# Transformer layer with cross-attention, rotary self-attention and top-two mixture-of-experts feed-forward

A Trainium2 kernel in raw Bass, and a series of changes to it. Each change is traced through the code, then its result is given.

One block per engine holds the program: the sync engine loads weights, context and experts, and the other four run the attention stages as a software pipeline over `TT` = 8 token tiles. A router tail then places tokens in expert slots, and a loop of two halves, each of four experts and `NT` = 44 weight tiles, runs the feed-forward. For each weight tile the scalar, vector and gpsimd engines split raw weights into high and low parts, the tensor engine runs `up` into PSUM banks 0 to 5, Gelu and a product follow, and `down` accumulates in banks 6 and 7. Rings of `RW` = 4 weight slots and `RH` = 3 hidden slots are guarded by semaphores that start at 1, so that `done(half_, n)` names tile `n` finished and `wait_freed` names a slot released.

## The inputs

The reference program's inputs, by name, type and shape:

~~~text
x: float32 [32, 32, 256]
ctx_1024: float32 [32, 257, 256]
mask_1x1xSxS2_ik1: int32 [1, 1, 32, 257]
L0_xattn_Wq: float32 [256, 256]
L0_xattn_bq: float32 [256]
L0_xattn_Wk: float32 [256, 256]
L0_xattn_bk: float32 [256]
L0_xattn_Wv: float32 [256, 256]
L0_xattn_bv: float32 [256]
L0_xattn_Wo: float32 [256, 256]
L0_xattn_bo: float32 [256]
L0_attn_W_Q: float32 [256, 256]
L0_attn_W_K: float32 [256, 256]
L0_attn_W_V: float32 [256, 256]
L0_attn_W_O: float32 [256, 256]
L0_ffn_router_w: float32 [256, 8]
L0_ffn_w0_kernel: float32 [8, 256, 1368]
L0_ffn_w1_kernel: float32 [8, 256, 1368]
L0_ffn_wo_kernel: float32 [8, 1368, 256]
~~~

## The kernel

This version passes the check below. Parts that the changes do not touch are left out, as marked.

~~~python
from contextlib import ExitStack
import concourse.bass as bass
from concourse import mybir
F32 = mybir.dt.float32
F32R = mybir.dt.float32r
I32 = mybir.dt.int32
ALU = mybir.AluOpType
ACT = mybir.ActivationFunctionType
X = mybir.AxisListType.X
P = 128
B, S, D = 32, 32, 256
SC = 257
NH, DH = 16, 16
KH = D // P
BT = P // S
TT = B // BT
HG = P // S
G = NH // HG
E, CAP = 8, 32
HF = 1368
HT = -(-HF // P)
SL = TT * CAP
WF = 3
SP_ = SL // P
EPS = 1e-5
RW, RH = 4, 3
EQ = 4
NT = EQ * HT
MASKED = -1e20
NC_ = 128 + 128 + 16 + 8 + 8 + 32 + 4 + 8 + 8 + 256
# ... lines 31 to 36 left out
    angle = (p % S).astype(np.float32)[:, None] * freq
    cos, sin = np.cos(angle), np.sin(angle)
    causal = np.where(np.arange(S)[None, :] <= (p % S)[:, None], 0.0, -1e30)
    block = (p % 64)[:, None] // DH == np.arange(HG)
    expert = np.broadcast_to(np.arange(E) - E, (P, E))
    first_slot = np.broadcast_to(CAP * np.arange(E), (P, E))
    slot = np.broadcast_to(np.arange(E * CAP), (P, E * CAP))
    parts = [ident, before, np.repeat(cos, 2, 1), sin, -sin, causal, block, expert, first_slot, slot]
    table = np.concatenate([np.asarray(t, np.float32) for t in parts], 1)
    assert table.shape == (P, NC_)
    return table
def build(nc, x, ctx_in, mask, weights, xbq, xbk, xbv, xbo, router, w0, w1, wo, table, out):
    with ExitStack() as stack:
        program(nc, stack, x, ctx_in, mask, weights, xbq, xbk, xbv, xbo, router, w0, w1, wo, table, out)
def program(nc, stack, x, ctx_in, mask, weights, xbq, xbk, xbv, xbo, router, w0, w1, wo, table, out):
    def sb(name, shape, dt=F32, scope=stack):
        return scope.enter_context(nc.sbuf_tensor(name, shape, dt))
    def f(ap):
        return ap.bitcast(F32)
    tab = sb("tab", [P, NC_])
    at = [0]
    def column(n):
        at[0] += n
        return tab[:, at[0] - n:at[0]]
    ident, before = column(P), column(P)
    cos16, sin8, nsin8 = column(DH), column(DH // 2), column(DH // 2)
    causal, block, expert_no, first_slot, slot_no = column(S), column(HG), column(E), column(E), column(E * CAP)
    ones = sb("ones", [P, P])
    half = sb("half", [P, TT])
    WT_hi = sb("WT_hi", [P, 8, KH, D], F32R)
    WT_lo = sb("WT_lo", [P, 8, KH, D], F32R)
    x_sb = sb("x_sb", [P, TT, D])
    stat_all = sb("stat_all", [P, TT, NH, 2])
    crossed = ExitStack()
    O_all = sb("O_all", [P, TT, D], scope=crossed)
    VL_all = sb("VL_all", [P, TT, D], scope=crossed)
    crossed.close()
    y_hi, y_lo = sb("y_hi", [P, TT, D], F32R), sb("y_lo", [P, TT, D], F32R)
    bias_col = sb("bias_col", [P, 3 * KH])
    bq_col, bk_col, bv_col = (bias_col[:, KH * i:KH * i + KH] for i in range(3))
    bo_row = sb("bo_row", [P, D])
    router_sb = sb("router_sb", [P, KH, E])
    C_all = sb("C_all", [P, TT, E * CAP])
    XT_hi = sb("XT_hi", [P, KH, E, SL], F32R)
    XT_lo = sb("XT_lo", [P, KH, E, SL], F32R)
    early = ExitStack()
    mask_i = sb("mask_i", [P, SC], I32, early)
    mask_add = sb("mask_add", [P, SC], scope=early)
    QT = sb("QT", [P, KH, TT * P], scope=early)
    KLT = sb("KLT", [P, KH, B], scope=early)
    ctx_raw = sb("ctx_raw", [P, 4, KH, D], scope=early)
    prep = ExitStack()
    bias_raw = sb("bias_raw", [3 * KH, P], scope=prep)
    xn = sb("xn", [P, TT, D], scope=prep)
    bn = sb("bn", [P, TT, 6], scope=prep)
    mv = sb("mv", [P, TT, 2], scope=prep)
    rstd = sb("rstd", [P, TT], scope=prep)
# ... lines 94 to 102 left out
    KT = sb("KT", [P, 2, KH, SC + 1], scope=early)
    V = sb("V", [P, 4, 2, D], scope=early)
# ... lines 105 to 108 left out
    PT = sb("PT", [P, 2, 2, G, P], scope=early)
# ... lines 110 to 144 left out
    CT = sb("CT", [P, TT, 2, P])
# ... lines 146 to 149 left out
    Y = sb("Y", [P, TT, 2, D])
    fin = sb("fin", [P, 4, D])
    bank = stack.enter_context(nc.psum_tensor("bank", [P, 8, 512], F32))
    bk = [bank[:, i, :] for i in range(8)]
    names = """const_in x_in bias_in bo_in last_in w_made w_hi w_lo router_in mask_in xbo_done
# ... lines 155 to 163 left out
        r_x_made r_x_kept diag_zero
        split_act split_dve split_pool h_made gelu_done h_done hhi_done hlo_done y_made
        y_read_act y_read_dve ct_made ct_read comb_made fin_done out_done hi2 turns_ve turns_po""".split()
    sm = {n: stack.enter_context(nc.semaphore(n)) for n in names}
    w_in = [stack.enter_context(nc.semaphore(f"w_in{i}")) for i in range(8)]
    ctx_in_sem = [stack.enter_context(nc.semaphore(f"ctx_in{i}")) for i in range(4)]
    CH = [(0, 4), (4, 8), (8, HT)]
    raw_in = [stack.enter_context(nc.semaphore(f"raw_in{i}")) for i in range(len(CH))]
    def width(t):
        return min(P, HF - t * P)
# ... lines 174 to 185 left out
    NS = len(slots)
    RAW_DMAS = [3, 3, 4]
    def split_ready(eng, e, t):
        for c, (t0, t1) in enumerate(CH):
            if t == t0:
                eng.wait_ge(raw_in[c], 16 * RAW_DMAS[c] * (e + 1))
    def exists(n, count):
        return not isinstance(n, int) or 0 <= n < count
    def beyond(n, least):
        return not isinstance(n, int) or n >= least
    def one(n):
        return slice(n, n + 1) if isinstance(n, int) else bass.ds(n, 1)
    def tile_of(array, t):
        return array[:, one(t), :].rearrange("p a n -> p (a n)")
    def halves(ap):
        return ap.rearrange("p (k n) -> p k n", k=KH)
    def front(t):
        return bk[1] if isinstance(t, int) and t == TT - 1 else bk[2]
    def back(t):
        return bk[5] if isinstance(t, int) and t == TT - 1 else bk[6]
    def values_of(t):
        return Vs[:, int(isinstance(t, int) and t == TT - 1)]
    BATCHES = [(0, TT - 2), (TT - 2, TT)]
    def late_weights(j, u):
        return {0: (3, 4), 1: (5, 6), 2: (7,)}.get(u, ()) if isinstance(j, int) and j == 0 else ()
    def pipeline(step):
        def run(eng):
            for j in range(3):
                step(j)
            with eng.Fori(3, TT - 1) as j:
                step(j)
            step(TT - 1)
        return run
    def wait_freed(eng, name, half_, n, ring):
        eng.wait_ge(sm[name], NT * half_ + max(n - ring + 1, 0) + 1)
    def done(half_, n):
        return NT * half_ + n + 2
    block_ = stack.enter_context(nc.Block())
    @block_.sync
    def _(sp):
        def load_weight(i):
            sp.dma_start(w_raw[:, i, :, :], weights[i].rearrange("(o p) n -> p o n", p=P)).then_inc(w_in[i], 16)
        sp.dma_start(tab[:, :], table).then_inc(sm["const_in"], 16)
        for i in range(WF):
            load_weight(i)
        sp.dma_start(last_raw[:, :], ctx_in[:, SC - 1, :]).then_inc(sm["last_in"], 16)
        for i, vec in enumerate((xbq, xbk, xbv)):
            sp.dma_start(bias_raw[KH * i:KH * i + KH, :], vec.rearrange("(k p) -> k p", p=P)).then_inc(sm["bias_in"], 16)
        sp.dma_start(x_sb[:, :, :], x.rearrange("(j b) s d -> (b s) j d", b=BT)).then_inc(sm["x_in"], 16)
        sp.dma_start(bo_row[:, :], xbo.rearrange("(a n) -> a n", a=1).broadcast_to([P, D])).then_inc(sm["bo_in"], 16)
        for h in range(HG):
            sp.dma_start(mask_i[h * S:(h + 1) * S, :], mask[0, 0]).then_inc(sm["mask_in"], 16)
        def load_ctx(j, first):
            for u in range(4):
                b = 4 * j + u
                if not first:
                    sp.wait_ge(sm["ctx_turned"], b - 3)
                src = ctx_in[bass.ds(b, 1), 0:2 * P, :] if not isinstance(b, int) else ctx_in[b:b + 1, 0:2 * P, :]
                sp.dma_start(ctx_raw[:, u, :, :], src.rearrange("a (t p) d -> p (a t) d", p=P)).then_inc(ctx_in_sem[u], 16)
        load_ctx(0, True)
        for i in range(WF, 8):
            load_weight(i)
        sp.dma_start(router_sb[:, :, :], router.rearrange("(k p) e -> p k e", p=P)).then_inc(sm["router_in"], 16)
        with sp.Fori(1, TT) as j:
            load_ctx(j, False)
        def load_expert(e, first):
            for c, (t0, t1) in enumerate(CH):
                if not first:
                    for s in ("split_act", "split_dve", "split_pool"):
                        sp.wait_ge(sm[s], HT * (e - 1) + t1 + 1)
                a, z = t0 * P, min(t1 * P, HF)
                for n, w in enumerate((w0, w1)):
                    src = w[bass.ds(e, 1), :, a:z] if not first else w[e:e + 1, :, a:z]
                    sp.dma_start(raw01[:, n, :, a:z], src.rearrange("a (k p) n -> p (a k) n", p=P)).then_inc(raw_in[c], 16)
                full = z // P * P
                src = wo[bass.ds(e, 1), a:full, :] if not first else wo[e:e + 1, a:full, :]
                sp.dma_start(raw2[:, t0:full // P, :], src.rearrange("a (t p) n -> p (a t) n", p=P)).then_inc(raw_in[c], 16)
                if full < z:
                    src = wo[bass.ds(e, 1), full:z, :] if not first else wo[e:e + 1, full:z, :]
                    sp.dma_start(raw2[0:z - full, HT - 1, :], src.rearrange("a p n -> p (a n)")).then_inc(raw_in[c], 16)
        sp.wait_ge(sm["o_read"], B)
        sp.wait_ge(sm["stats_moved"], B)
        load_expert(0, True)
        with sp.Fori(1, E) as e:
            load_expert(e, False)
        sp.wait_ge(raw_in[0], 16 * RAW_DMAS[0] * E)
        sp.sem_inc(raw_in[0], 16 * RAW_DMAS[0])
        out_v = out.rearrange("(j b) s d -> (b s) j d", b=BT)
        for j in range(TT):
            sp.wait_ge(sm["fin_done"], j + 1)
            sp.dma_start(out_v[:, j, :], fin[:, j % 4, :]).then_inc(sm["out_done"], 16)
        sp.wait_ge(sm["out_done"], 16 * TT)
    @block_.tensor
    def _(pe):
        pe.wait_ge(sm["const_in"], 16)
        for n, (kind, i) in enumerate(slots):
            dst = bk[n % 8]
            free_slot(pe, n)
            if kind == "bias":
                pe.wait_ge(sm["bias_in"], 48)
                last = pe.transpose(dst[:, 0:3 * KH], bias_raw[:, :], ident[0:3 * KH, 0:3 * KH])
            elif kind == "w":
                pe.wait_ge(w_in[i], 16)
                for k in range(KH):
                    for o in range(KH):
                        last = pe.transpose(dst[:, k * D + o * P:k * D + (o + 1) * P],
                                            w_raw[:, i, o, k * P:(k + 1) * P], ident)
            elif kind == "xT":
                pe.wait_ge(sm["ln1_done"], 2 * i + 2)
                for k in range(KH):
                    for j in range(2):
                        last = pe.transpose(dst[:, k * D + j * P:k * D + (j + 1) * P],
                                            xn[:, 2 * i + j, k * P:(k + 1) * P], ident)
            elif kind == "q":
                t, n0 = i // 2, i % 2 * 512
# ... lines 301 to 411 left out
        def turn_weight(i):
            pe.wait_ge(w_in[i], 16)
            if i >= WF + 2:
                pe.wait_ge(sm["w_lo"], i - WF - 1)
            for k in range(KH):
                for o in range(KH):
                    last = pe.transpose(bk[(2, 6)[(i - WF) % 2]][:, k * D + o * P:k * D + (o + 1) * P],
                                        w_raw[:, i, o, k * P:(k + 1) * P], ident)
            last.then_inc(sm["w_made"], 1)
# ... lines 421 to 469 left out
        def scores(t, gp, gh):
            if not exists(t, TT):
                return
            if (gp, gh) == (0, 0):
                pe.wait_ge(sm["b_kT"], t + 1)
                pe.wait_ge(sm["b_qT"], t + 1)
            elif (gp, gh) == (1, 0):
                pe.wait_ge(sm["b_s0_made"], t + 1)
            for b in range(BT):
                at_ = ((gp * 2 + gh) * BT + b) * S
                last = pe.matmul(front(t)[:, at_:at_ + S], qTb[64 * gp:64 * gp + 64, gh, b, :, :],
                                 kT[64 * gp:64 * gp + 64, gh, b * S:(b + 1) * S], start=True, stop=True)
            if gh == 1:
                last.then_inc(sm[("b_s0_made", "b_s_made")[gp]], 1)
# ... lines 484 to 490 left out
        def self_outputs(t, g):
            if not exists(t, TT):
                return
            if g == 0:
                pe.wait_ge(sm["b_pT_act"], t + 1)
                pe.wait_ge(sm["b_pT_dve"], t + 1)
            for h in range(HG):
                c = (g * HG + h) * (DH + 1)
                last = pe.matmul(back(t)[:, c:c + DH + 1], PTd[:, g, h, :, :], values_of(t)[:, g * HG + h, :], start=True, stop=True)
            if g == G - 1:
                last.then_inc(sm["b_o_made"], 1)
# ... lines 502 to 557 left out
                elif u == 2:
                    project_cross(j - 1)
                elif u == 3:
                    project_self(j - 1, False)
                    turn_self(j - 2)
                keys(b + 1, (u + 1) % 4)
                if u == 0:
                    turn_router(j - 3)
                elif u == 1:
                    scores(j - 2, 1, 0)
                elif u == 2:
                    self_outputs(j - 2, 0)
                turn_probs(b - 1, (u - 1) % 4, 0)
                if u == 2:
                    self_outputs(j - 2, 1)
                turn_probs(b - 1, (u - 1) % 4, 1)
                if u == 1:
                    scores(j - 2, 1, 1)
                elif u == 2:
                    self_outputs(j - 2, 2)
                values(b + 1, (u + 1) % 4)
                if u == 0:
                    scores(j - 2, 0, 0)
                elif u == 2:
                    self_outputs(j - 2, 3)
                for i in late_weights(j, u):
                    turn_weight(i)
        pipeline(step)(pe)
        pe.sem_inc(sm["h_made"], 1)
        def positions(k):
            t0, t1 = BATCHES[k]
            n = (t1 - t0) * E
            pe.wait_ge(sm["r_chosen"], k + 1)
            pe.matmul(bk[0][:, 0:2 * n], before, chosen[:, :, t0:t1, :], start=True, stop=True)
            pe.matmul(bk[0][:, 2 * n:3 * n], ones[:, :], chosen[:, 0, t0:t1, :], start=True, stop=True)\
              .then_inc(sm["r_pos_made"], 1)
        def dispatch(t):
            pe.wait_ge(sm["c_kept"], t + 1)
            pe.wait_ge(sm["r_disp"], t + 1)
            if t >= 1:
                pe.wait_ge(sm["r_x_kept"], t)
            for i, src in enumerate((y_hi, y_lo)):
                for m in range(KH):
                    last = pe.matmul(bk[3 + i][:, m * D:(m + 1) * D], src[:, t, m * P:(m + 1) * P], disp[:, t % 2, :],
                                     start=True, stop=True)
            last.then_inc(sm["r_x_made"], 1)
        def turn_weights_of(i):
            if i >= 1:
                pe.wait_ge(sm["ct_read"], i)
            for q in range(4):
                t, k = 2 * i + q // 2, q % 2
                last = pe.transpose(bk[7][:, q * P:(q + 1) * P], C_all[:, t, k * P:(k + 1) * P], ident)
            last.then_inc(sm["ct_made"], 1)
        y_, z = TT - 2, TT - 1
        turn_probs(B - 1, (B - 1) % 4, 0)
        project_self(y_, True)
        project_out(y_ - 1)
        turn_probs(B - 1, (B - 1) % 4, 1)
        outputs(B - 2, (B - 2) % 4)
        turn_qk(y_)
        outputs(B - 1, (B - 1) % 4)
        turn_router(y_ - 1)
        scores(y_, 0, 0)
        scores(y_, 0, 1)
        turn_cross(z)
        scores(y_, 1, 0)
        project_cross(z)
        scores(y_, 1, 1)
        logits(y_ - 1)
        turn_norm(z)
        project_self(z, False)
        turn_self_probs(y_)
        project_self(z, True)
        turn_qk(z)
        self_outputs(y_, 0)
        self_outputs(y_, 1)
        scores(z, 0, 0)
        positions(0)
        scores(z, 0, 1)
        scores(z, 1, 0)
        scores(z, 1, 1)
        self_outputs(y_, 2)
        self_outputs(y_, 3)
        turn_self(y_)
        dispatch(0)
        turn_self_probs(z)
        project_out(y_)
        dispatch(1)
        for g in range(G):
            self_outputs(z, g)
        turn_router(y_)
        turn_self(z)
        logits(y_)
        dispatch(2)
        project_out(z)
        dispatch(3)
        turn_router(z)
        logits(z)
        dispatch(4)
        turn_weights_of(0)
        turn_weights_of(1)
        dispatch(5)
        turn_weights_of(2)
        positions(1)
        dispatch(y_)
        dispatch(z)
        turn_weights_of(3)
        pe.wait_ge(sm["r_x_kept"], TT)
        pe.wait_ge(sm["ct_read"], 4)
        def up(half_, n):
            if n >= NT:
                return
            e, t = EQ * half_ + n // HT, n % HT
            w = width(t)
            pe.wait_ge(sm["split_act"], done(half_, n))
            pe.wait_ge(sm["split_dve"], done(half_, n))
            wait_freed(pe, "h_done", half_, n, RH)
            for i in range(2):
                for k in range(KH):
                    last = product3(pe, bk[3 * i + n % RH][0:w, 0:SL], W01_hi[:, n % RW, i, k, 0:w],
                                    W01_lo[:, n % RW, i, k, 0:w], XT_hi[:, k, one(e), :], XT_lo[:, k, one(e), :],
                                    k == 0, k == KH - 1)
            last.then_inc(sm["h_made"], 1)
        def down(half_, n):
            q, t = n // HT, n % HT
            w = width(t)
            pe.wait_ge(sm["hhi_done"], done(half_, n))
            pe.wait_ge(sm["hlo_done"], done(half_, n))
            pe.wait_ge(sm["split_pool"], done(half_, n))
            if t == 0:
                for by in ("y_read_act", "y_read_dve"):
                    pe.wait_ge(sm[by], EQ * half_ + max(q - 1, 0) + 1)
            for h in range(SP_):
                last = product3(pe, bk[6 + q % 2][:, h * D:(h + 1) * D], hid_hi[0:w, n % RW, h * P:(h + 1) * P],
                                hid_lo[0:w, n % RW, h * P:(h + 1) * P], W2_hi[0:w, n % RW, :], W2_lo[0:w, n % RW, :],
                                t == 0 and h == 0, t == HT - 1 and h == SP_ - 1)
            last.then_inc(sm["y_made"], 1)
        pe.sem_inc(sm["y_made"], 1)
        with pe.Fori(0, E // EQ) as half_:
            up(half_, 0)
            up(half_, 1)
            for n in range(NT):
                up(half_, n + 2)
                down(half_, n)
        pe.wait_ge(sm["y_read_dve"], E + 1)
        pe.wait_ge(sm["y_read_act"], E + 1)
        for t in range(TT):
            for k in range(2):
                last = pe.matmul(bk[t][:, 0:D], CT[:, t, k, :], Y[:, t, k, :], start=k == 0, stop=k == 1)
            last.then_inc(sm["comb_made"], 1)
    @block_.scalar
    def _(ac):
        for n, (kind, i) in enumerate(slots):
            src = bk[n % 8]
            ac.wait_ge(sm["first_made"], n + 1)
            if kind == "bias":
                last = ac.activation(bias_col[:, :], src[:, 0:3 * KH], ACT.Copy)
            elif kind == "w":
                last = ac.activation(WT_hi[:, i, :, :], src.rearrange("p (k n) -> p k n", k=KH), ACT.Copy)
            elif kind == "xT":
                last = ac.activation(xnT_hi[:, :, i * D:(i + 1) * D], src.rearrange("p (k n) -> p k n", k=KH), ACT.Copy)
            elif kind == "q":
                t, n0 = i // 2, i % 2 * 512
                last = ac.activation(QT[:, t, n0:n0 + 512], src, ACT.Identity, bias=bq_col[:, t:t + 1])
            elif kind == "lastT":
                last = ac.activation(lastT_hi[:, :, :, :].rearrange("p k b s -> p (k b) s"),
# ... lines 724 to 796 left out
        def split_self(t):
            keep(t, "b_oT_made", O2T_hi[:, :, :], halves(back(t)[:, 0:D]), "b_oT_hi")
# ... lines 799 to 854 left out
        pipeline(step)(ac)
        def split(half_, n):
            if n >= NT:
                return
            e, t = EQ * half_ + n // HT, n % HT
            w = width(t)
            split_ready(ac, e, t)
            wait_freed(ac, "h_made", half_, n, RW)
            ac.activation(W01_hi[:, n % RW, :, :, 0:w].rearrange("p i k n -> p (i k) n"),
                          raw01[:, :, :, t * P:t * P + w].rearrange("p i k n -> p (i k) n"), ACT.Copy)\
              .then_inc(sm["split_act"], 1)
        def keep_expert(half_, q):
            ac.wait_ge(sm["y_made"], done(half_, HT * q + HT - 1))
            for g in range(2):
                dst = Y[q * CAP:(q + 1) * CAP, g::4, one(half_), :].rearrange("p h a n -> p (h a) n")
                last = ac.activation(dst, halves(bk[6 + q % 2][g * CAP:(g + 1) * CAP, :]), ACT.Copy)
            last.then_inc(sm["y_read_act"], 1)
        ac.sem_inc(sm["split_act"], 1)
        ac.sem_inc(sm["gelu_done"], 1)
        ac.sem_inc(sm["hhi_done"], 1)
        ac.sem_inc(sm["y_read_act"], 1)
        def router_exp(k):
            t0, t1 = BATCHES[k]
            ac.wait_ge(sm["r_shifted"], k + 1)
            ac.activation(eq_[:, t0:t1, :], rest[:, t0:t1, :], ACT.Exp).then_inc(sm["r_exp"], 1)
        def keep_inputs(t):
            ac.wait_ge(sm["r_x_made"], t + 1)
            for i, dst in enumerate((XT_hi, XT_lo)):
                last = ac.activation(dst[:, :, :, t * CAP:(t + 1) * CAP],
                                     bk[3 + i].rearrange("p (k e c) -> p k e c", k=KH, e=E), ACT.Copy)
            last.then_inc(sm["r_x_kept"], 1)
        def keep_weights_of(i):
            ac.wait_ge(sm["ct_made"], i + 1)
            ac.activation(CT[:, 2 * i:2 * i + 2, :, :], bk[7].rearrange("p (t k n) -> p t k n", t=2, k=2), ACT.Copy)\
              .then_inc(sm["ct_read"], 1)
        y_, z = TT - 2, TT - 1
        keep_probs(B - 1, (B - 1) % 4)
        keep_self_values(y_)
        keep_self_keys(y_)
        keep_router(y_ - 1)
        split_cross(z)
        keep_logits(y_ - 1)
        split_norm(z)
        self_exp(y_)
        router_exp(0)
        spread_probs(y_)
        keep_self_values(z)
        keep_self_keys(z)
        self_exp(z)
        split_self(y_)
        keep_inputs(0)
        spread_probs(z)
        keep_inputs(1)
        keep_router(y_)
        split_self(z)
        keep_logits(y_)
        keep_inputs(2)
        keep_inputs(3)
        keep_router(z)
        keep_logits(z)
        keep_inputs(4)
        keep_weights_of(0)
        keep_weights_of(1)
        router_exp(1)
        for n in range(3):
            split(0, n)
        keep_inputs(5)
        keep_weights_of(2)
        keep_inputs(y_)
        keep_inputs(z)
        keep_weights_of(3)
        with ac.Fori(0, E // EQ) as half_:
            for n in range(NT):
                w = width(n % HT)
                ac.wait_ge(sm["h_made"], done(half_, n))
                wait_freed(ac, "h_done", half_, n, RH)
                ac.activation(act[0:w, n % RH, :], bk[n % RH][0:w, 0:SL], ACT.Gelu_apprx_tanh).then_inc(sm["gelu_done"], 1)
                split(half_, n + 3)
                ac.wait_ge(sm["h_done"], done(half_, n))
                wait_freed(ac, "y_made", half_, n, RW)
                ac.activation(hid_hi[0:w, n % RW, :], hid[0:w, n % RH, :], ACT.Copy).then_inc(sm["hhi_done"], 1)
                if n % HT == 2 and n > HT:
                    keep_expert(half_, n // HT - 1)
            split(half_ + 1, 0)
            keep_expert(half_, EQ - 1)
            split(half_ + 1, 1)
            split(half_ + 1, 2)
    @block_.vector
    def _(ve):
        ve.memset(ones[:, :], 1.0)
        ve.memset(half[:, :], -0.5).then_inc(sm["ones_set"], 1)
        def low(n, kind, i):
            ve.wait_ge(sm["first_act"], n + 1)
            src = bk[n % 8]
            if kind == "w":
                hi, lo = WT_hi[:, i, :, :], WT_lo[:, i, :, :]
            elif kind == "xT":
                hi, lo = xnT_hi[:, :, i * D:(i + 1) * D], xnT_lo[:, :, i * D:(i + 1) * D]
            if kind == "lastT":
                hi, lo = (z[:, :, :, :].rearrange("p k b s -> p (k b) s") for z in (lastT_hi, lastT_lo))
                src = src[:, 0:KH * B].unsqueeze(2).broadcast_to([P, KH * B, S])
            else:
                src = halves(src)
            ve.tensor_tensor(lo, src, f(hi), ALU.subtract).then_inc(sm["first_dve"], 1)
        for n, (kind, i) in enumerate(slots):
            if kind in ("w", "lastT"):
                low(n, kind, i)
        ve.wait_ge(sm["x_in"], 16)
        for j in range(TT):
            ve.bn_stats(bn[:, j, :], x_sb[:, j, :]).then_inc(sm["ln1_stats"], 1)
        ve.wait_ge(sm["ln1_stats"], TT)
        for j in range(TT):
            ve.bn_aggr(mv[:, j, :], bn[:, j, :]).then_inc(sm["ln1_stats"], 1)
        ve.wait_ge(sm["ln1_stats"], 2 * TT)
        ve.tensor_scalar(mv[:, :, 1], mv[:, :, 1], EPS, None, ALU.add).then_inc(sm["ln1_var"], 1)
# ... lines 970 to 990 left out
        def maxima(b, r, pair):
# ... lines 992 to 994 left out
            for q in range(2):
                g = 2 * pair + q
                if beyond(b, 2):
                    ve.wait_ge(sm["p_ready"], 4 * b - 7 + g)
                ve.sem_inc(sm["turns_ve"], 1)
                ve.tensor_tensor_reduce(Sc[:, r % 2, g, 0:SC], bk[3 + q][:, 0:SC], mask_add[:, :], -0.25, 3e38,
                                        ALU.add, ALU.min, nmax[:, r % 2, g:g + 1]).then_inc(sm["s_read"], 1)
# ... lines 1002 to 1029 left out
        def invert_sums(t):
# ... lines 1031 to 1033 left out
            if beyond(t, 1):
                ve.wait_ge(sm["a_norm"], t)
            ve.sem_inc(sm["turns_ve"], 1)
            ve.reciprocal(rinv[:, :], stat_all[:, one(t), :, 1].rearrange("p a h -> p (a h)")).then_inc(sm["a_inv"], 1)
        def split_cross(t):
# ... lines 1039 to 1045 left out
        def add_and_norm(t, who, part):
# ... lines 1047 to 1060 left out
            if beyond(t, 1):
                ve.wait_ge(sm[who + "_y"], t)
            ve.sem_inc(sm["turns_ve"], 1)
            ve.bn_stats(ln_bn[who][:, :], tile_of(x_sb, t)).then_inc(sm[who + "_bn"], 1)
            ve.wait_ge(sm[who + "_bn"], t + 1)
            ve.sem_inc(sm["turns_ve"], 1)
            ve.bn_aggr(ln_mv[who][:, :], ln_bn[who][:, :]).then_inc(sm[who + "_mv"], 1)
            ve.wait_ge(sm[who + "_mv"], t + 1)
# ... lines 1069 to 1076 left out
        def split_self(t):
            low_parts(t, "b_oT_hi", O2T_lo[:, :, :], halves(back(t)[:, 0:D]), O2T_hi[:, :, :], "b_oT_lo")
# ... lines 1079 to 1091 left out
        def spread_queries(t):
            if not exists(t, TT):
                return
            ve.wait_ge(sm["b_kT"], t + 1)
            if beyond(t, 1):
                ve.wait_ge(sm["b_s_made"], t)
            ve.tensor_tensor(qTb[:, :, :, :, :].rearrange("p k b h s -> p (k b) h s"),
                             front(t)[:, 0:D].rearrange("p (kb s) -> p kb s", s=S).unsqueeze(2).broadcast_to([P, KH * BT, HG, S]),
                             block.unsqueeze(1).unsqueeze(3).broadcast_to([P, KH * BT, HG, S]), ALU.mult)\
              .then_inc(sm["b_qT"], 1)
        flat = lambda t: t[:, :, :, :, :].rearrange("p a g b s -> p (a g b) s")
        def shift_scores(t):
            if not exists(t, TT):
                return
            ve.wait_ge(sm["b_s_made"], t + 1)
            if beyond(t, 1):
                ve.wait_ge(sm["b_exp"], t)
            ve.scalar_tensor_tensor(out=flat(sc2), in0=front(t).rearrange("p (q s) -> p q s", s=S), scalar=0.25,
                                    in1=causal.unsqueeze(1).broadcast_to([P, NH, S]), op0=ALU.mult, op1=ALU.add)\
              .then_inc(sm["b_scaled"], 1)
            ve.wait_ge(sm["b_scaled"], t + 1)
            ve.tensor_reduce(mx2[:, :], flat(sc2), X, ALU.max).then_inc(sm["b_max"], 1)
            ve.wait_ge(sm["b_max"], t + 1)
            ve.tensor_tensor(flat(sc2), flat(sc2), mx2[:, :].unsqueeze(2).broadcast_to([P, NH, S]), ALU.subtract)\
              .then_inc(sm["b_shift"], 1)
        def normalise(t):
            if not exists(t, TT):
                return
            ve.wait_ge(sm["b_o_made"], t + 1)
            sums = back(t)[:, 0:NH * (DH + 1)].rearrange("p (h d) -> p h d", d=DH + 1)
            ve.reciprocal(inv2[:, :], sums[:, :, DH]).then_inc(sm["b_inv"], 1)
            ve.wait_ge(sm["b_inv"], t + 1)
            ve.tensor_tensor(O2[:, :].rearrange("p (h d) -> p h d", d=DH), sums[:, :, 0:DH],
                             inv2[:, :].unsqueeze(2).broadcast_to([P, NH, DH]), ALU.mult).then_inc(sm["b_o"], 1)
# ... lines 1126 to 1139 left out
        def step(j):
            for u in range(4):
# ... lines 1142 to 1166 left out
                if u == 1:
                    shift_scores(j - 2)
                elif u == 2:
                    add_and_norm(j - 1, "b", 1)
# ... lines 1171 to 1195 left out
        def choose(k, c):
            t, n, per_expert, per_tile = batch(k)
            src = (gates, rest)[c]
            chain(ve.tensor_reduce(gate[:, c, t], src[:, t, :], X, ALU.max))
            chain(ve.tensor_tensor(eq_[:, t, :], src[:, t, :], per_expert(gate[:, c, :]), ALU.is_equal))
            chain(ve.tensor_tensor(pick[:, t, :], eq_[:, t, :], per_tile(expert_no), ALU.mult))
            chain(ve.tensor_reduce(lowest[:, t], pick[:, t, :], X, ALU.min))
            chain(ve.tensor_tensor(chosen[:, c, t, :], per_tile(expert_no), per_expert(lowest), ALU.is_equal))
            if c == 0:
                chain(ve.tensor_tensor(weighted[:, t, :], chosen[:, 0, t, :], gates[:, t, :], ALU.mult))
                chain(ve.tensor_tensor(rest[:, t, :], gates[:, t, :], weighted[:, t, :], ALU.subtract))
            else:
                ve.sem_inc(sm["r_chosen"], 1)
        def slots_of(k):
            t, n, _, _ = batch(k)
            ve.wait_ge(sm["r_pos_made"], k + 1)
            bank_pos = bk[0][:, 0:3 * n * E].rearrange("p (w t e) -> p w t e", w=3, t=n)
            chain(ve.tensor_scalar(counted[:, t, :], bank_pos[:, 2], float(CAP), None, ALU.min))
            ve.tensor_copy(pos[:, 0, t, :], bank_pos[:, 0])
            chain(ve.tensor_tensor(pos[:, 1, t, :], bank_pos[:, 1], counted[:, t, :], ALU.add))
            chain(ve.tensor_scalar(over[:, :, t, :], pos[:, :, t, :], float(CAP), 1e4, ALU.is_ge, ALU.mult))
            chain(ve.tensor_tensor(over[:, :, t, :], over[:, :, t, :], pos[:, :, t, :], ALU.add))
            chain(ve.tensor_tensor(over[:, :, t, :], over[:, :, t, :],
                                   first_slot.unsqueeze(1).unsqueeze(1).broadcast_to([P, 2, n, E]), ALU.add))
            chain(ve.tensor_tensor(over[:, :, t, :], over[:, :, t, :], chosen[:, :, t, :], ALU.mult))
            chain(ve.tensor_reduce(slot_of[:, :, t], over[:, :, t, :], X, ALU.add))
        def weigh(t):
            ve.tensor_scalar(C_all[:, t, :], slot_no, slot_of[:, 0, t:t + 1], gate[:, 0, t:t + 1], ALU.is_equal, ALU.mult)
            if t >= 2:
                ve.wait_ge(sm["r_both"], t - 1)
            ve.tensor_scalar(second[:, t % 2, :], slot_no, slot_of[:, 1, t:t + 1], gate[:, 1, t:t + 1],
                             ALU.is_equal, ALU.mult).then_inc(sm["r_first"], 1)
        def tokens_of(t):
            ve.wait_ge(sm["r_both"], t + 1)
            if t >= 2:
                ve.wait_ge(sm["r_x_made"], t - 1)
            ve.tensor_scalar(disp[:, t % 2, :], C_all[:, t, :], 0.0, None, ALU.not_equal).then_inc(sm["r_disp"], 1)
        y_, z = TT - 2, TT - 1
        keep_probs(B - 1, (B - 1) % 4, 0)
        add_and_norm(y_ - 1, "c", 0)
        keep_probs(B - 1, (B - 1) % 4, 1)
        keep_outputs(B - 2, (B - 2) % 4)
        add_and_norm(y_ - 1, "c", 1)
        invert_sums(z)
        spread_queries(y_)
        keep_outputs(B - 1, (B - 1) % 4)
        split_cross(z)
        add_and_norm(z, "b", 0)
        add_and_norm(z, "b", 1)
        split_norm(z)
        shift_scores(y_)
        rotate(z)
        shift_logits(0)
        spread_probs(y_)
        gates_of(0)
        choose(0, 0)
        spread_queries(z)
        choose(0, 1)
        slots_of(0)
        shift_scores(z)
        weigh(0)
        weigh(1)
        tokens_of(0)
        normalise(y_)
        split_self(y_)
        tokens_of(1)
        spread_probs(z)
        weigh(2)
        add_and_norm(y_, "c", 0)
        add_and_norm(y_, "c", 1)
        tokens_of(2)
        weigh(3)
        tokens_of(3)
        weigh(4)
        normalise(z)
        split_self(z)
        add_and_norm(z, "c", 0)
        tokens_of(4)
        add_and_norm(z, "c", 1)
        weigh(5)
        tokens_of(5)
        shift_logits(1)
        gates_of(1)
        choose(1, 0)
        choose(1, 1)
        slots_of(1)
        weigh(y_)
        weigh(z)
        tokens_of(y_)
        tokens_of(z)
        def split(half_, n):
            if n >= NT:
                return
            e, t = EQ * half_ + n // HT, n % HT
            w = width(t)
            split_ready(ve, e, t)
            ve.wait_ge(sm["split_act"], done(half_, n))
            wait_freed(ve, "h_made", half_, n, RW)
            ve.tensor_tensor(W01_lo[:, n % RW, :, :, 0:w].rearrange("p i k n -> p (i k) n"),
                             raw01[:, :, :, t * P:t * P + w].rearrange("p i k n -> p (i k) n"),
                             f(W01_hi[:, n % RW, :, :, 0:w]).rearrange("p i k n -> p (i k) n"), ALU.subtract)\
              .then_inc(sm["split_dve"], 1)
        def keep_expert(half_, q):
            ve.wait_ge(sm["y_made"], done(half_, HT * q + HT - 1))
            for g in range(2, 4):
                dst = Y[q * CAP:(q + 1) * CAP, g::4, one(half_), :].rearrange("p h a n -> p (h a) n")
                last = ve.tensor_copy(dst, halves(bk[6 + q % 2][g * CAP:(g + 1) * CAP, :]))
            last.then_inc(sm["y_read_dve"], 1)
        ve.sem_inc(sm["split_dve"], 1)
        ve.sem_inc(sm["h_done"], 1)
        ve.sem_inc(sm["hlo_done"], 1)
        ve.sem_inc(sm["y_read_dve"], 1)
        for n in range(3):
            split(0, n)
        with ve.Fori(0, E // EQ) as half_:
            for n in range(NT):
                w = width(n % HT)
                ve.wait_ge(sm["gelu_done"], done(half_, n))
                wait_freed(ve, "hhi_done", half_, n, RH)
                wait_freed(ve, "hlo_done", half_, n, RH)
                ve.tensor_tensor(hid[0:w, n % RH, :], bk[3 + n % RH][0:w, 0:SL], act[0:w, n % RH, :], ALU.mult)\
                  .then_inc(sm["h_done"], 1)
                split(half_, n + 3)
                ve.wait_ge(sm["hhi_done"], done(half_, n))
                wait_freed(ve, "y_made", half_, n, RW)
                ve.tensor_tensor(hid_lo[0:w, n % RW, :], hid[0:w, n % RH, :], f(hid_hi[0:w, n % RW, :]), ALU.subtract)\
                  .then_inc(sm["hlo_done"], 1)
                if n % HT == 2 and n > HT:
                    keep_expert(half_, n // HT - 1)
            split(half_ + 1, 0)
            keep_expert(half_, EQ - 1)
            split(half_ + 1, 1)
            split(half_ + 1, 2)
        for j in range(TT):
            ve.wait_ge(sm["comb_made"], j + 1)
            if j >= 4:
                ve.wait_ge(sm["out_done"], 16 * 4)
            ve.tensor_tensor(fin[:, j % 4, :], bk[j][:, 0:D], x_sb[:, j, :], ALU.add).then_inc(sm["fin_done"], 1)
    @block_.gpsimd
    def _(po):
        po.wait_ge(sm["ones_set"], 1)
        po.wait_ge(sm["ln1_var"], 1)
        po.tensor_tensor(rstd[:, :], mv[:, :, 1], half[:, :], ALU.pow).then_inc(sm["ln1_rstd"], 1)
        po.wait_ge(sm["const_in"], 16)
        po.wait_ge(sm["bo_in"], 16)
        po.wait_ge(sm["ln1_done"], TT)
        for j in range(TT):
            po.tensor_tensor(x_sb[:, j, :], x_sb[:, j, :], bo_row[:, :], ALU.add).then_inc(sm["xbo_done"], 1)
        po.wait_ge(sm["first_act"], NS)
        po.wait_ge(sm["first_dve"], sum(by_dve))
        def spread(b, r):
            if not exists(b, B):
                return
            if beyond(b, 2):
                po.wait_ge(sm["s_made"], 2 * b - 2)
            for_b = slice(b * S, (b + 1) * S) if isinstance(b, int) else bass.ds(b * S, S)
            po.tensor_tensor(Qb[:, r % 2, :, :, :], QT[:, :, for_b].unsqueeze(2).broadcast_to([P, KH, HG, S]),
                             block.unsqueeze(1).unsqueeze(3).broadcast_to([P, KH, HG, S]), ALU.mult)\
              .then_inc(sm["qb_ready"], 1)
            po.tensor_copy(KT[:, r % 2, :, 2 * P:SC], KLT[:, :, one(b)]).then_inc(sm["kl_ready"], 1)
        def by_head(ap):
# ... lines 1357 to 1378 left out
        def power(t, who):
            if not exists(t, TT):
                return
            po.wait_ge(sm[who + "_var"], t + 1)
            po.tensor_tensor(ln_r[who][:, :], ln_mv[who][:, 1:2], half[:, 0:1], ALU.pow).then_inc(sm[who + "_r"], 1)
        def keep_normed(t):
            if not exists(t, TT):
                return
            po.wait_ge(sm["c_y"], t + 1)
            po.sem_inc(sm["turns_po"], 1)
            po.tensor_copy(tile_of(y_hi, t), y2[:, :]).then_inc(sm["c_rounded"], 1)
            po.wait_ge(sm["c_rounded"], t + 1)
# ... lines 1391 to 1431 left out
        po.wait_ge(sm["r_x_kept"], TT)
        po.sem_inc(sm["split_pool"], 1)
        with po.Fori(0, E // EQ) as half_:
            for n in range(NT):
                e, t = EQ * half_ + n // HT, n % HT
                w = width(t)
                split_ready(po, e, t)
                wait_freed(po, "y_made", half_, n, RW)
                po.sem_inc(sm["turns_po"], 1)
                po.tensor_copy(W2_hi[0:w, n % RW, :], raw2[0:w, t, :]).then_inc(sm["hi2"], 1)
                po.wait_ge(sm["hi2"], NT * half_ + n + 1)
                po.tensor_tensor(W2_lo[0:w, n % RW, :], raw2[0:w, t, :], f(W2_hi[0:w, n % RW, :]), ALU.subtract)\
                  .then_inc(sm["split_pool"], 1)
_SQUARE = ["L0_xattn_Wq", "L0_xattn_Wk", "L0_xattn_Wv", "L0_xattn_Wo", "L0_attn_W_Q", "L0_attn_W_K", "L0_attn_W_V",
           "L0_attn_W_O"]
_INS = ["x", "ctx_1024", "mask_1x1xSxS2_ik1", *_SQUARE, "L0_xattn_bq", "L0_xattn_bk", "L0_xattn_bv", "L0_xattn_bo",
        "L0_ffn_router_w", "L0_ffn_w0_kernel", "L0_ffn_w1_kernel", "L0_ffn_wo_kernel"]
def make(nc, arrays):
    ap = {n: nc.dram_tensor(f"in_{n}", a.shape, mybir.dt.from_np(a.dtype), kind="ExternalInput").ap()
          for n, a in arrays.items()}
    out = nc.dram_tensor("out", (B, S, D), F32, kind="ExternalOutput").ap()
# ... lines 1453 to 1466 left out
~~~

## The check

Each version is built for the chip and then run in the instruction-level simulator with its race detector on. The run must end, and the outputs must be finite and agree with the reference within bounds. A version can fail by a data race (a PSUM bank conflict among them), a semaphore race, a deadlock, NaN or inf, wrong values, a read of memory that it has not written, or a refusal by the build. The simulator fills memory that was never written with NaN and refuses most reads of bytes that still belong to an earlier tile.

## Change 1, to the kernel above

~~~diff
--- before.py
+++ after.py
@@ -692,6 +692,7 @@
                                 hid_lo[0:w, n % RW, h * P:(h + 1) * P], W2_hi[0:w, n % RW, :], W2_lo[0:w, n % RW, :],
                                 t == 0 and h == 0, t == HT - 1 and h == SP_ - 1)
             last.then_inc(sm["y_made"], 1)
+        pe.sem_inc(sm["h_made"], 1)
         pe.sem_inc(sm["y_made"], 1)
         with pe.Fori(0, E // EQ) as half_:
             up(half_, 0)
~~~

The change adds an increment of `h_made` on the tensor engine, just before the `y_made` increment that precedes the expert loop. Two things are to be checked: whether `h_made` reaches `done(half_, n)` only after the matmuls of `up(half_, n)` have finished in their banks, and whether `wait_freed` on `h_made` keeps `split` from overwriting a `W01_hi` or `W01_lo` slot that `up` still reads.

After `pipeline(step)(pe)` the kernel already runs `pe.sem_inc(sm["h_made"], 1)`, so the added line brings `h_made` to 2 before `up(0, 0)` is issued. The first Gelu waits for `done(0, 0)`, which is 2, and for `h_done` at 1, which `ve.sem_inc(sm["h_done"], 1)` supplies. It then reads `bk[0][0:128, 0:256]`. `up(0, 0)` writes those same columns of `bk[0]`, and its waits, `split_act` and `split_dve` at 2 and `h_done` at 1, do not depend on that Gelu. The scalar read and the matmul writes of bank 0 are unordered in all four quadrants. The Trainium skill's page "PSUM — Partial Sum Buffer" says that the hardware does not arbitrate such a pair.

`split(half_, n + 3)` refills the slot that `up(half_, n - 1)` read. It stands behind the Gelu's wait for 44·`half_` + n + 2, which with one surplus count still covers that `up`. `split(1, 0)` to `split(1, 2)` wait for 45, now 43 finished `up` calls, and their slots were last read by tiles 40 to 42. The vector split follows `split_act`. The slots hold; bank 0 is a data race.

Verdict: it fails with a data race.

Result: the version failed with a data race.

~~~text
PsumBankConflict: PSUM bank conflict (core 0): PE WRITE(bank) and the earlier Activation READ(bank) both use PSUM bank 0, partitions 0-31, and nothing orders them: the earlier instruction is Activation instruction #426 and engine PE is only synchronized with Activation instructions through #425. Two engines may not access one 2048-byte PSUM bank within the same 32-partition quadrant at the same time, reads included and whether or not their bytes overlap (here partitions 0-127 on Activation and 0-127 on PE): the bank is one single-ported RAM per partition and the hardware does not arbitrate. On trn2 the NEFF runs to completion and NRT reports TRAINIUM_NC_ERROR_TYPE_PSUM_COLLISION (NRT_EXEC_COMPLETED_WITH_ERR, code 1004), a colliding read can return corrupted data and a colliding Activation or DVE write is mostly dropped; measured for every pairing of a PE write, an Activation read or write and a DVE read or write in one block, clean across quadrants and across banks. Order the two with a semaphore wait, or put them on different banks. (neuron-cc's scheduler fences such pairs, in a pass concourse does not run; Tile serializes the accesses to each PSUM bank.)
[cut]
~~~

## Change 2, to the kernel above

~~~diff
--- before.py
+++ after.py
@@ -268,8 +268,6 @@
         load_expert(0, True)
         with sp.Fori(1, E) as e:
             load_expert(e, False)
-        sp.wait_ge(raw_in[0], 16 * RAW_DMAS[0] * E)
-        sp.sem_inc(raw_in[0], 16 * RAW_DMAS[0])
         out_v = out.rearrange("(j b) s d -> (b s) j d", b=BT)
         for j in range(TT):
             sp.wait_ge(sm["fin_done"], j + 1)
@@ -583,7 +581,6 @@
                 for i in late_weights(j, u):
                     turn_weight(i)
         pipeline(step)(pe)
-        pe.sem_inc(sm["h_made"], 1)
         def positions(k):
             t0, t1 = BATCHES[k]
             n = (t1 - t0) * E
@@ -632,9 +629,9 @@
         self_outputs(y_, 0)
         self_outputs(y_, 1)
         scores(z, 0, 0)
-        positions(0)
         scores(z, 0, 1)
         scores(z, 1, 0)
+        positions(0)
         scores(z, 1, 1)
         self_outputs(y_, 2)
         self_outputs(y_, 3)
@@ -692,6 +689,7 @@
                                 hid_lo[0:w, n % RW, h * P:(h + 1) * P], W2_hi[0:w, n % RW, :], W2_lo[0:w, n % RW, :],
                                 t == 0 and h == 0, t == HT - 1 and h == SP_ - 1)
             last.then_inc(sm["y_made"], 1)
+        pe.sem_inc(sm["h_made"], 1)
         pe.sem_inc(sm["y_made"], 1)
         with pe.Fori(0, E // EQ) as half_:
             up(half_, 0)
@@ -916,14 +914,14 @@
         keep_weights_of(0)
         keep_weights_of(1)
         router_exp(1)
-        for n in range(3):
-            split(0, n)
         keep_inputs(5)
         keep_weights_of(2)
         keep_inputs(y_)
         keep_inputs(z)
         keep_weights_of(3)
         with ac.Fori(0, E // EQ) as half_:
+            for n in range(3):
+                split(half_, n)
             for n in range(NT):
                 w = width(n % HT)
                 ac.wait_ge(sm["h_made"], done(half_, n))
@@ -935,10 +933,7 @@
                 ac.activation(hid_hi[0:w, n % RW, :], hid[0:w, n % RH, :], ACT.Copy).then_inc(sm["hhi_done"], 1)
                 if n % HT == 2 and n > HT:
                     keep_expert(half_, n // HT - 1)
-            split(half_ + 1, 0)
             keep_expert(half_, EQ - 1)
-            split(half_ + 1, 1)
-            split(half_ + 1, 2)
     @block_.vector
     def _(ve):
         ve.memset(ones[:, :], 1.0)
@@ -1252,9 +1247,9 @@
         spread_queries(z)
         choose(0, 1)
         slots_of(0)
-        shift_scores(z)
         weigh(0)
         weigh(1)
+        shift_scores(z)
         tokens_of(0)
         normalise(y_)
         split_self(y_)
@@ -1305,9 +1300,9 @@
         ve.sem_inc(sm["h_done"], 1)
         ve.sem_inc(sm["hlo_done"], 1)
         ve.sem_inc(sm["y_read_dve"], 1)
-        for n in range(3):
-            split(0, n)
         with ve.Fori(0, E // EQ) as half_:
+            for n in range(3):
+                split(half_, n)
             for n in range(NT):
                 w = width(n % HT)
                 ve.wait_ge(sm["gelu_done"], done(half_, n))
@@ -1322,10 +1317,7 @@
                   .then_inc(sm["hlo_done"], 1)
                 if n % HT == 2 and n > HT:
                     keep_expert(half_, n // HT - 1)
-            split(half_ + 1, 0)
             keep_expert(half_, EQ - 1)
-            split(half_ + 1, 1)
-            split(half_ + 1, 2)
         for j in range(TT):
             ve.wait_ge(sm["comb_made"], j + 1)
             if j >= 4:
~~~

The change drops the final `raw_in[0]` increment, moves the `h_made` increment to just before the expert loop, issues each half's first three `split` calls at the loop head, and moves `positions(0)` and `shift_scores(z)` later. Two things are to be checked: whether the waits of `positions(0)`, `slots_of(0)` and `shift_scores(z)` form no cycle, and whether every `split` finds its `raw_in` and `h_made` counts reachable.

`positions(0)` waits for `r_chosen` at 1, which the vector engine gives at the end of `choose(0, 1)`. `spread_queries(z)`, ahead of that, needs `b_s_made` at 7 from `scores(y_, 1, 1)`, issued earlier, and gives the `b_qT` that `scores(z, 0, 0)` needs. Then `r_pos_made` releases `slots_of(0)`, `weigh(0)` and `weigh(1)` wait for nothing, and `shift_scores(z)` needs `b_s_made` at 8 from `scores(z, 1, 1)`, which follows `positions(0)`. Both engines meet the two events in one order, in separate banks 0 and 1, so there is no circle.

`split` now covers tiles 0 to 43 of halves 0 and 1, so `e` ends at 7. The largest `raw_in` waits are 384, 384 and 512, exactly what eight loads deliver. `split(1, 0)` needs 240; that load waits for split counts of 38, tile 36 of half 0.

`h_made` gets its single initial count after `ct_read` reaches 4, which `keep_weights_of(3)` supplies before the first `split`. `split(1, 0)` needs 45 = 1 + 44, every `up` of half 0, so the refilled slots are read. `done(0, 0)` = 2 still requires `up(0, 0)`.

Verdict: it passes the check.

Result: the version passed the check.

## Change 3, on top of change 2

~~~diff
--- before.py
+++ after.py
@@ -62,6 +62,7 @@
     cos16, sin8, nsin8 = column(DH), column(DH // 2), column(DH // 2)
     causal, block, expert_no, first_slot, slot_no = column(S), column(HG), column(E), column(E), column(E * CAP)
     ones = sb("ones", [P, P])
+    gelu_first = sb("gelu_first", [P, 1])
     half = sb("half", [P, TT])
     WT_hi = sb("WT_hi", [P, 8, KH, D], F32R)
     WT_lo = sb("WT_lo", [P, 8, KH, D], F32R)
@@ -581,6 +582,7 @@
                 for i in late_weights(j, u):
                     turn_weight(i)
         pipeline(step)(pe)
+        pe.sem_inc(sm["h_made"], 1)
         def positions(k):
             t0, t1 = BATCHES[k]
             n = (t1 - t0) * E
@@ -629,9 +631,9 @@
         self_outputs(y_, 0)
         self_outputs(y_, 1)
         scores(z, 0, 0)
+        positions(0)
         scores(z, 0, 1)
         scores(z, 1, 0)
-        positions(0)
         scores(z, 1, 1)
         self_outputs(y_, 2)
         self_outputs(y_, 3)
@@ -914,14 +916,15 @@
         keep_weights_of(0)
         keep_weights_of(1)
         router_exp(1)
+        ac.activation(gelu_first[:, :], half[:, 0:1], ACT.Gelu_apprx_tanh)
+        for n in range(3):
+            split(0, n)
         keep_inputs(5)
         keep_weights_of(2)
         keep_inputs(y_)
         keep_inputs(z)
         keep_weights_of(3)
         with ac.Fori(0, E // EQ) as half_:
-            for n in range(3):
-                split(half_, n)
             for n in range(NT):
                 w = width(n % HT)
                 ac.wait_ge(sm["h_made"], done(half_, n))
@@ -933,6 +936,9 @@
                 ac.activation(hid_hi[0:w, n % RW, :], hid[0:w, n % RH, :], ACT.Copy).then_inc(sm["hhi_done"], 1)
                 if n % HT == 2 and n > HT:
                     keep_expert(half_, n // HT - 1)
+            with ac.Fori(half_, E // EQ - 1):
+                for n in range(3):
+                    split(half_ + 1, n)
             keep_expert(half_, EQ - 1)
     @block_.vector
     def _(ve):
@@ -1247,9 +1253,9 @@
         spread_queries(z)
         choose(0, 1)
         slots_of(0)
+        shift_scores(z)
         weigh(0)
         weigh(1)
-        shift_scores(z)
         tokens_of(0)
         normalise(y_)
         split_self(y_)
@@ -1300,9 +1306,9 @@
         ve.sem_inc(sm["h_done"], 1)
         ve.sem_inc(sm["hlo_done"], 1)
         ve.sem_inc(sm["y_read_dve"], 1)
+        for n in range(3):
+            split(0, n)
         with ve.Fori(0, E // EQ) as half_:
-            for n in range(3):
-                split(half_, n)
             for n in range(NT):
                 w = width(n % HT)
                 ve.wait_ge(sm["gelu_done"], done(half_, n))
@@ -1317,6 +1323,9 @@
                   .then_inc(sm["hlo_done"], 1)
                 if n % HT == 2 and n > HT:
                     keep_expert(half_, n // HT - 1)
+            with ve.Fori(half_, E // EQ - 1):
+                for n in range(3):
+                    split(half_ + 1, n)
             keep_expert(half_, EQ - 1)
         for j in range(TT):
             ve.wait_ge(sm["comb_made"], j + 1)
~~~

The change adds a one-column Gelu into `gelu_first` and an `h_made` increment after the pipeline, hoists the early `split` calls, guards the next half's with an inner `Fori`, and moves `positions(0)` and `shift_scores(z)` earlier. Two things are to be checked: whether the inner `Fori` makes each tile split exactly once, and whether `h_made` at `done(half_, n)` means that `up(half_, n)` has finished.

The hoisted calls split tiles 0 to 2 of half 0 once, and each half's loop splits tiles 3 to 43. The inner `Fori(half_, E // EQ - 1)` runs from `half_` to 1: one trip in half 0. That gives 3 + 41 + 3 = 47 splits on each of the two engines by the end of half 0. Each tile of half 0 is split exactly once.

`h_made` is incremented after the pipeline and again before the expert loop, so it is 2 with no `up` run. The tensor engine makes the second increment after `ct_read` reaches 4, from `keep_weights_of(3)`, the scalar instruction directly ahead of the loop's first Gelu. That Gelu waits for `done(0, 0)` = 2 and `h_done` at 1, both already granted by bare increments, and reads `bk[0][0:128, 0:256]`. `up(0, 0)` writes the same region of bank 0 after `split_act` and `split_dve` at 2 and `h_done` at 1, none of which the Gelu supplies. Read and write of one bank in the same quadrants have no order, so the version has a data race; the Gelu can also read what stood in the bank before.

Verdict: it fails with a data race.

Result: the version failed with a data race.

~~~text
PsumBankConflict: PSUM bank conflict (core 0): PE WRITE(bank) and the earlier Activation READ(bank) both use PSUM bank 0, partitions 0-31, and nothing orders them: the earlier instruction is Activation instruction #427 and engine PE is only synchronized with Activation instructions through #426. Two engines may not access one 2048-byte PSUM bank within the same 32-partition quadrant at the same time, reads included and whether or not their bytes overlap (here partitions 0-127 on Activation and 0-127 on PE): the bank is one single-ported RAM per partition and the hardware does not arbitrate. On trn2 the NEFF runs to completion and NRT reports TRAINIUM_NC_ERROR_TYPE_PSUM_COLLISION (NRT_EXEC_COMPLETED_WITH_ERR, code 1004), a colliding read can return corrupted data and a colliding Activation or DVE write is mostly dropped; measured for every pairing of a PE write, an Activation read or write and a DVE read or write in one block, clean across quadrants and across banks. Order the two with a semaphore wait, or put them on different banks. (neuron-cc's scheduler fences such pairs, in a pass concourse does not run; Tile serializes the accesses to each PSUM bank.)
[cut]
~~~
